# A change to a kernel

A Trainium2 kernel in raw Bass. Each change is traced through the code before it is run; then its result is given, and at the end why.

## The inputs

From the reference program:

~~~python
kernel_name = 'mk_gps_d1_gnn_r8_93bc4c'
~~~

The reference program's inputs, by name, type and shape:

~~~text
x: float32 [6250, 256]
src: int32 [106250]
dst: int32 [106250]
edge_weight: float32 [106250]
edge_weight_n2: float32 [106250]
L0_gnn_weight_low: float32 [256, 256]
L0_gnn_weight_high: float32 [256, 256]
L0_gnn_weight_mlp: float32 [256, 256]
L0_gnn_att_vec_low: float32 [256, 1]
L0_gnn_att_vec_high: float32 [256, 1]
L0_gnn_att_vec_mlp: float32 [256, 1]
L0_gnn_att_vec: float32 [3, 3]
L0_mix_w_qkv: float32 [256, 768]
L0_mix_b_qkv: float32 [768]
L0_mix_kln_g: float32 [32]
L0_mix_kln_b: float32 [32]
L0_mix_vln_g: float32 [32]
L0_mix_vln_b: float32 [32]
L0_mix_w1: float32 [256, 256]
L0_mix_b1: float32 [256]
L0_mix_w2: float32 [256, 256]
L0_mix_b2: float32 [256]
L0_ffn_attention_mask: float32 [8, 1, 1, 512]
L0_ffn_wr: float32 [256, 1]
L0_ffn_br: float32 [1]
L0_ffn_w1: float32 [256, 1024]
L0_ffn_b1: float32 [1024]
L0_ffn_w2: float32 [1024, 256]
L0_ffn_b2: float32 [256]
~~~

## The kernel

This version passes the check below. Parts that the changes do not touch are left out, as marked.

~~~python
from contextlib import ExitStack
import concourse.bass as bass
from concourse import mybir
F32 = mybir.dt.float32
F16 = mybir.dt.float16
I32 = mybir.dt.int32
U16 = mybir.dt.uint16
BF16 = mybir.dt.bfloat16
ALU = mybir.AluOpType
ACT = mybir.ActivationFunctionType
# ... lines 11 to 17 stand in the diff
GS = 10
# ... lines 19 to 26 stand in the diff
    return bass.ds(start, size)
def wait(eng, sem, value):
    if isinstance(value, int) and value <= 0:
        return
    eng.wait_ge(sem, value)
def build(nc, a, out):
    N, D = a["x"].shape
    E = a["src"].shape[0]
    HID = a["L0_ffn_w1"].shape[1]
    T = -(-N // P)
    TAIL = N - (T - 1) * P
    NB = 2 * T
    KD = D // P
    KF = HID // P
    HEADS, HC = 8, 32
    G = -(-E // (P * BB))
# ... lines 43 to 46 left out
    UNITS = GC // 2
    STEPS = PR * UNITS
    CAP = 2 * STEPS
    CHUNKS = G * STEPS
# ... lines 51 to 58 stand in the diff
    EARLY = 3
    Q = T // 2
    NW = 27
    FOUR = 4
    NQ = -(-T // FOUR)
# ... lines 64 to 70 stand in the diff
        sems = {}
        def S(name):
            if name not in sems:
                sems[name] = ctx.enter_context(nc.semaphore(name))
            return sems[name]
# ... lines 76 to 78 left out
        arena_a = sb("arena", [P, AW])
        def place_at(at, shape, dt=F32):
            n = 1
            for m in shape[1:]:
                n *= m
            width = n if dt in (F32, I32) else -(-n // 2)
            assert at + width <= AW, (at, shape)
            flat = arena_a[0:shape[0], at:at + width]
            if dt != F32:
                flat = flat.bitcast(dt)
            if len(shape) == 2:
                return flat
            names = "abcd"[:len(shape) - 1]
            return flat.rearrange(f"p ({' '.join(names)}) -> p {' '.join(names)}", **dict(zip(names, shape[1:])))
        class Region:
            def __init__(self, at):
                self.at = at
            def take(self, shape, dt=F32):
                t = place_at(self.at, shape, dt)
                n = 1
                for m in shape[1:]:
                    n *= m
                self.at += n if dt in (F32, I32) else -(-n // 2)
                return t
        base = sb("base", [P, T * D])
        side = sb("side", [P, T * D])
# ... lines 105 to 107 left out
        MIXED = r1.at
# ... lines 109 to 119 left out
        SORTED = r1.at
        oh = r1.take([P, BB, NB], BF16)
        prod = r1.take([P, BB, NB + GS], F16)
# ... lines 123 to 126 left out
        diag = r1.take([P, NB])
        rankf = r1.take([P, GROUPS * NB], F16)
        stage_rec = r1.take([P, 2, GC * 4])
        iota_q = r1.take([P, STEPS], U16)
        r2 = Region(MIXED)
        w1f = r2.take([P, KD, HID])
        w2f = r2.take([P, KF, D])
        wlow = r2.take([P, KD, D])
        whigh = r2.take([P, KD, D])
        att_rows = r2.take([P, 2, D])
# ... lines 137 to 144 stand in the diff
        cand = r2.take([P, 15])
        cnt = r2.take([P, 15])
        thr = r2.take([P, 2, 5])
# ... lines 148 to 159 stand in the diff
        def lead_take(where, shape, dt=F32):
            n = 1
            for m in shape[1:]:
                n *= m
            width = n if dt in (F32, I32) else -(-n // 2)
            at = lead[where]
            lead[where] = at + width
            assert lead[where] <= T * D
            flat = (base if where == "base" else side)[0:shape[0], at:at + width]
            if dt != F32:
                flat = flat.bitcast(dt)
            if len(shape) == 2:
                return flat
            names = "abcd"[:len(shape) - 1]
            return flat.rearrange(f"p ({' '.join(names)}) -> p {' '.join(names)}", **dict(zip(names, shape[1:])))
        digit = lead_take("base", [P, 3, SLOTS], I32)
        h12 = lead_take("base", [P, 2, SLOTS], BF16)
        oh2 = lead_take("base", [P, SLOTS * H2], BF16)
        oh1 = lead_take("side", [P, SLOTS * H1], BF16)
        grid = lead_take("base", [P, H1, HG], I32)
        grid_eq = lead_take("base", [P, H1, HG])
        jmask = lead_take("base", [P, HG])
        hmask = lead_take("base", [P, H1])
        spread = lead_take("base", [P, H2, H1, H2])
        hsel = lead_take("base", [P, G * H2, HG])
        hcnt = lead_take("base", [P, G, H2])
        cnt_i = lead_take("base", [P, G], I32)
        cnt_b = lead_take("base", [P, G], I32)
# ... lines 188 to 196 left out
        ddi = lead_take("base", [P, G], I32)
        dlo = lead_take("base", [P, G], I32)
        pclip = lead_take("side", [1, NR])
        pint = lead_take("side", [1, NR], I32)
        ptab = lead_take("side", [1, NR], I32)
        pparts = lead_take("side", [1, 3, T], I32)
        halfdiff = lead_take("side", [P, P])
        wqkv = lead_take("side", [P, KD, 3 * D])
        bqkv = lead_take("side", [P, 3 * D])
        wkv = lead_take("side", [P, KD, 2 * D])
        wq = lead_take("side", [P, KD, D])
        bkv = lead_take("side", [P, 2 * D])
        bkv3 = lead_take("side", [P, 2 * D], BF16)
        row32 = lead_take("side", [P, P], I32)
# ... lines 211 to 220 left out
        before = sb("before", [P, P], BF16)
# ... lines 222 to 239 left out
        packed = sb("packed", [1, T], I32)
# ... lines 241 to 265 left out
        here_nodes = sb("here_nodes", [P, 2, BK])
        sg = sb("sg", [P, 8, 3])
        nr = sb("nr", [P, 8])
        nri = sb("nri", [P, 2], I32)
# ... lines 270 to 276 left out
        bank = [ctx.enter_context(nc.psum_tensor(f"bank{i}", [P, 512], F32)) for i in range(8)]
        psT = bank[2].rearrange("p (k u n) -> p k u n", k=KD, u=2)
        KVB = (3, 4, 6, 7)
        RANKS = GROUPS * NB
        DEST = 320
        block = ctx.enter_context(nc.Block())
        def schedule(eng, slot):
            for n in range(2):
                slot(n, n, n, n + 1, n - 1, None, None)
            with eng.Fori(1, 5) as it:
                for par in range(2):
                    n = 2 * it + par
                    slot(n, par, n, n + 1, n - 1, None, None)
            for n in range(10, MIX + 2):
                slot(n, n % 2, n if n < NQ else None, n + 1 if n + 1 < NQ else None, n - 1 if n - 1 < NQ else None,
                     n - MIX if n >= MIX else None, n - MIX - 1 if n > MIX else None)
            with eng.Fori(8, 12) as it:
                for par in range(2):
                    n = 2 * it + par
                    slot(n, par, None, None, None, n - MIX, n - MIX - 1)
            for n in range(24, G):
                slot(n, n % 2, None, None, None, n - MIX if n - MIX < NQ else None, n - MIX - 1)
        def tiles_of(a):
# ... lines 300 to 319 stand in the diff
            stage(2, True, True, True, False)
            with eng.Fori(3, T) as i:
                stage(i, True, True, True, True)
# ... lines 323 to 327 left out
        def quad_rows(dram, a):
            v = dram[ds(a * FOUR * P, FOUR * P), :] if not isinstance(a, int) else dram[a * FOUR * P:(a + 1) * FOUR * P, :]
# ... lines 330 to 334 left out
        def _(sp):
            sp.wait_ge(S("raw_padded"), 3)
            for k, name in ((0, "src"), (3, "dst"), (1, "edge_weight"), (2, "edge_weight_n2")):
                v = a[name]
                dst = raw[:, k, :].bitcast(I32) if k in (0, 3) else raw[:, k, :]
                sem = S("src_loaded") if k == 0 else S("raw_loaded")
                with nc.allow_non_contiguous_dma(reason="the few edges beyond whole columns"):
# ... lines 342 to 344 left out
            sp.dma_start(bqkv[:, :], a["L0_mix_b_qkv"].rearrange("(o n) -> o n", o=1).to_broadcast([P, 3 * D])).then_inc(S("qkv_loaded"), 16)
            def load_x(a, par):
                wait(sp, S("xn_ready"), a - 1)
                sp.sem_inc(S("sp_tick"), 1)
# ... lines 349 to 353 left out
            def store_xn(a):
                sp.wait_ge(S("xn_ready"), a + 1)
                sp.sem_inc(S("sp_tick"), 1)
# ... lines 357 to 362 left out
            cols = dict(reason="biases by partition")
            sp.dma_start(att_mlp[:, :], a["L0_gnn_att_vec_mlp"].rearrange("d o -> o d").to_broadcast([P, D])).then_inc(S("w_loaded"), 16)
            sp.dma_start(br[:, :], a["L0_ffn_br"].rearrange("(o n) -> o n", o=1).to_broadcast([P, 1])).then_inc(S("w_loaded"), 16)
            sp.dma_start(att9[:, :], a["L0_gnn_att_vec"].rearrange("(o a) b -> o (a b)", o=1).to_broadcast([P, 9])).then_inc(S("w_loaded"), 16)
            for r, t in ((a["L0_mix_vln_g"], gam_v), (a["L0_mix_vln_b"], bet_v)):
                sp.dma_start(t[:, :], r.rearrange("(o n) -> o n", o=1).to_broadcast([P, HC])).then_inc(S("w_loaded"), 16)
            with nc.allow_non_contiguous_dma(**cols):
# ... lines 370 to 381 left out
            sp.dma_start(b2m[:, :], a["L0_mix_b2"].rearrange("(o n) -> o n", o=1).to_broadcast([P, D])).then_inc(S("w_loaded"), 16)
# ... lines 383 to 385 left out
            with sp.Fori(1, 5) as it:
                for par in range(2):
                    store_xn(2 * it + par)
                    load_x(2 * it + par + 2, par)
# ... lines 390 to 395 left out
            def load_mix(a, par):
                wait(sp, S("l3_ready"), a - 1)
                sp.sem_inc(S("sp_tick"), 1)
                one = tiles_of(a) == 1
                if one:
# ... lines 401 to 404 left out
                sp.sem_inc(S("sp_tick"), 1)
                wait(sp, S("mxt_done"), 2 * a)
                sp.sem_inc(S("sp_tick"), 1)
                if one:
# ... lines 409 to 413 left out
            with sp.Fori(1, 6) as it:
                for par in range(2):
                    load_mix(2 * it + par, par)
# ... lines 417 to 421 left out
            sp.dma_start(x1[:, :], a["L0_ffn_b2"].rearrange("(o n) -> o n", o=1).to_broadcast([P, D])).then_inc(S("b2f_loaded"), 16)
            for k, name in enumerate(("L0_gnn_att_vec_low", "L0_gnn_att_vec_high")):
                sp.dma_start(att_rows[:, k, :], a[name].rearrange("d o -> o d").to_broadcast([P, D])).then_inc(S("rows_loaded"), 16)
            sp.dma_start(wr[:, :], a["L0_ffn_wr"].rearrange("d o -> o d").to_broadcast([P, D])).then_inc(S("rows_loaded"), 16)
# ... lines 426 to 444 stand in the diff
            relay(0, 0)
            relay(0, 1)
            with sp.Fori(1, COLS // RR) as kk:
                relay(kk, 0)
                relay(kk, 1)
            for u in range(-(-(COLS % RR) // GR)):
                relay(COLS // RR, u, min(GR, COLS % RR - u * GR))
# ... lines 452 to 460 left out
        def _(pool):
            def const(ins):
                ins.then_inc(S("const"), 1)
            pool.memset(raw[:, 0, :].bitcast(I32)[:, FULL:SLOTS], NB * BK).then_inc(S("raw_padded"), 1)
            pool.memset(raw[:, 3, :].bitcast(I32)[:, FULL:SLOTS], 0).then_inc(S("raw_padded"), 1)
            pool.memset(raw[:, 1:3, FULL:SLOTS], 0.0).then_inc(S("raw_padded"), 1)
            const(pool.iota(grid[:, :, :], pattern=[[HG, H1], [1, HG]], base=0, channel_multiplier=-1))
# ... lines 468 to 491 left out
            def scatter(g, par):
                pool.wait_ge(S("rec_staged"), g + 1)
                pool.sem_inc(S("pool_tick"), 1)
                pool.wait_ge(S("idx_ready"), g + 1)
                pool.sem_inc(S("pool_tick"), 1)
                for u in range(UNITS):
                    pool.indirect_dma_start(
                        rec_dram, bass.IndirectOffsetOnAxis(ap=idx[0:PR, par, u:u + 1], axis=0),
                        stage_rec[0:PR, par, u * 8:(u + 1) * 8], None).then_inc(S(f"scattered{par}"), 16)
            with pool.Fori(0, G // 2) as it:
                scatter(2 * it, 0)
                scatter(2 * it + 1, 1)
            pool.wait_ge(S("xn_stored"), 16 * NQ)
            pool.wait_ge(S("mix_read"), NQ)
            pool.wait_ge(S("l3_ready"), NQ)
            def gather(kk, columns=RR):
                for v in range(columns):
# ... lines 509 to 521 stand in the diff
            gather(COLS // RR, COLS % RR)
            pool.wait_ge(S("w_ready"), T)
            pool.affine_select(out=wkey[:, T - 1:T], in_=wall[:, T - 1:T], compare_op=ALU.is_ge, fill=SENTINEL,
                               base=TAIL - 1, pattern=[[0, 1]], channel_multiplier=-1).then_inc(S("w_masked"), 1)
        @block.vector
        def _(dve):
            chain = [0]
            def step(ins, do_wait=True):
                chain[0] += 1
                ins.then_inc(S("dve_step"), 1)
                if do_wait:
                    dve.wait_ge(S("dve_step"), chain[0])
            dve.wait_ge(S("raw_padded"), 3)
            dve.wait_ge(S("src_loaded"), 16 * 2)
            src_i = raw[:, 0, :].bitcast(I32)
            step(dve.tensor_scalar(digit[:, 0, :], src_i, 6, None, ALU.logical_shift_right), False)
            step(dve.tensor_scalar(digit[:, 1, :], src_i, 9, None, ALU.logical_shift_right), False)
            step(dve.tensor_scalar(digit[:, 2, :], src_i, 6, H2 - 1, ALU.logical_shift_right, ALU.bitwise_and))
            step(dve.tensor_copy(h12[:, 0, :], digit[:, 1, :]), False)
            step(dve.tensor_copy(h12[:, 1, :], digit[:, 2, :]))
            for k, (o, w) in enumerate(((oh1, H1), (oh2, H2))):
# ... lines 543 to 552 left out
            for k in range(H2):
                w = H1 if k < NB - (H1 - 1) * H2 else H1 - 1
                step(dve.tensor_copy(spread[:, k, 0:w, k], hmask[:, 0:w]), False)
            step(dve.tensor_scalar(neg98[:, :], ident[:, NB:NB + 1], -1.0, None, ALU.mult), False)
            step(dve.tensor_copy(iota32[:, :], row32[:, :]), False)
            step(dve.tensor_copy(bkt[:, :], digit[:, 0, :]))
            step(dve.tensor_tensor(earlier[:, :, :], iota_b[:, 0:GS].unsqueeze(2).to_broadcast([P, GS, GS]),
                                   iota_b[:, 0:GS].unsqueeze(1).to_broadcast([P, GS, GS]), ALU.is_gt), False)
            step(dve.tensor_scalar(nbase[:, :], ramp[:, 0:NB], float(BK), None, ALU.mult), False)
            step(dve.tensor_copy(io64[:, :], ramp[:, 0:BK]), False)
            dve.wait_ge(S("raw_loaded"), 16 * 6)
            step(dve.tensor_copy(raw[:, 0, :], src_i), False)
            step(dve.tensor_copy(raw[:, 3, :], raw[:, 3, :].bitcast(I32)))
            step(dve.scalar_tensor_tensor(raw[:, 0, FULL:SLOTS], bkt[:, FULL:SLOTS], float(NB), raw[:, 0, FULL:SLOTS],
                                          ALU.is_lt, ALU.mult), False)
            M = H1 * HG
            PER = 10
            dve.wait_ge(S("hist_done"), 1)
            for n in range(0, G, PER):
                w = min(PER, G - n) * H2
                step(dve.tensor_tensor(hsel[0:M, n * H2:n * H2 + w, :],
                                       bank[2 + n // PER][0:M, 0:w * HG].rearrange("p (b j) -> p b j", j=HG),
                                       jmask[0:M, :].unsqueeze(1).to_broadcast([M, w, HG]), ALU.mult))
# ... lines 576 to 591 left out
            dve.wait_ge(S("gstart_ready"), 1)
            step(dve.tensor_copy(gstart[0:NR, :], bank[6][0:NR, 64:65]))
            dve.scalar_tensor_tensor(delta[0:NR, :], excl[0:NR, :], gstart[0:NR, 0:1], lposs[0:NR, :],
                                     ALU.add, ALU.subtract).then_inc(S("delta_ready"), 1)
# ... lines 596 to 605 stand in the diff
            step(dve.tensor_copy(ddi[0:NR, :], bank[7][0:NR, 0:G]))
            step(dve.tensor_scalar(dlo[0:NR, :], ddi[0:NR, :], 255, None, ALU.bitwise_and))
            step(dve.tensor_tensor(dig[0:NR, :, 0], ddi[0:NR, :], dlo[0:NR, :], ALU.subtract), False)
            step(dve.tensor_copy(dig[0:NR, :, 1], dlo[0:NR, :]))
# ... lines 610 to 612 left out
            def one_hot(g):
                dve.tensor_scalar(diag[0:NB, :], ident[0:NB, 0:NB], lpo[0:NB, ds(g, 1)], None, ALU.mult)
                for s in range(GROUPS):
                    ins = dve.tensor_tensor(oh[:, s * GS:(s + 1) * GS, :], bkt[:, ds(g * BB + s * GS, GS)].unsqueeze(2).to_broadcast([P, GS, NB]),
                                            iota_b[:, 0:NB].unsqueeze(1).to_broadcast([P, GS, NB]), ALU.is_equal)
                ins.then_inc(S("oh_ready"), 1)
            def find_ties(g):
                b = bkt3[:, ds(g * GROUPS, GROUPS), :]
                dve.tensor_tensor(same4, b.unsqueeze(3).to_broadcast([P, GROUPS, GS, GS]),
                                  b.unsqueeze(2).to_broadcast([P, GROUPS, GS, GS]), ALU.is_equal).then_inc(S("same_set"), 1)
                dve.wait_ge(S("same_set"), g + 1)
                dve.tensor_tensor(prod4[:, :, :, NB:NB + GS], same4, earlier[:, :, :].unsqueeze(1).to_broadcast([P, GROUPS, GS, GS]),
                                  ALU.mult).then_inc(S("ties_set"), 1)
            def pick_rank(g):
                dve.wait_ge(S("rank_copied"), g + 1)
                dve.tensor_tensor(prod4[:, :, :, 0:NB], oh[:, :, :].rearrange("p (s j) b -> p s j b", s=GROUPS),
                                  rankf[:, :].rearrange("p (s b) -> p s b", s=GROUPS).unsqueeze(2).to_broadcast([P, GROUPS, GS, NB]),
                                  ALU.mult).then_inc(S("prod_set"), 1)
            def place(g, par):
                dve.wait_ge(S("prod_set"), g + 1)
                dve.wait_ge(S("ties_set"), g + 1)
                with nc.allow_low_precision(reason="whole numbers below 2 ** 13"):
# ... lines 635 to 638 left out
                if not (isinstance(g, int) and g < 2):
                    dve.wait_ge(S("quot_ready"), GROUPS * g - GROUPS)
                dve.tensor_tensor(p32[:, par, :], posi[:, :], gci[:, :], ALU.subtract).then_inc(S("pos_ready"), 1)
            def cells(g):
                dve.tensor_tensor(cell[:, :, :], gci[:, :].unsqueeze(2).to_broadcast([P, BB, GC]),
                                  ramp[:, 0:GC].unsqueeze(1).to_broadcast([P, BB, GC]), ALU.is_equal).then_inc(S("cell_hot"), 1)
            def cell_records(g):
                dve.wait_ge(S("cell_hot"), g + 1)
                wait(dve, S("quot_used"), GROUPS * g)
                for s in range(GROUPS):
                    t = slice(s * GS, (s + 1) * GS)
                    dve.tensor_tensor(cellrec[:, t, :].rearrange("p t (f c) -> p t f c", f=4),
                                      cell[:, t, :].unsqueeze(2).to_broadcast([P, GS, 4, GC]),
                                      raw[:, :, ds(g * BB + s * GS, GS)].rearrange("p f t -> p t f").unsqueeze(3).to_broadcast([P, GS, 4, GC]),
                                      ALU.mult).then_inc(S("cellrec_ready"), 1)
            def step_mask(g):
                wait(dve, S("dest_done"), g)
                dve.tensor_scalar(steps[0:NT, :], iota_q[0:NT, :], lq[0:NT, ds(g, 1)], None, ALU.is_ge).then_inc(S("steps_set"), 1)
            def destinations(g, par):
                dve.wait_ge(S("dest_done"), g + 1)
                if not (isinstance(g, int) and g < 2):
# ... lines 660 to 693 left out
            def ln_moments(a, par):
# ... lines 695 to 699 left out
                dve.sem_inc(S("dve_tick"), 1)
# ... lines 701 to 738 left out
            def mix_out(a, par):
# ... lines 740 to 749 left out
                dve.tensor_tensor(xl[:, par, 0:m, :], side[:, ds(FOUR * a * D, m * D)].rearrange("p (t d) -> p t d", d=D),
                                  att_mlp[:, :].unsqueeze(1).to_broadcast([P, m, D]), ALU.mult).then_inc(S("l3_prod"), 1)
                dve.wait_ge(S("l3_prod"), a + 1)
                dve.tensor_reduce(l3[:, ds(FOUR * a, m)], xl[:, par, 0:m, :], AX.X, ALU.add).then_inc(S("l3_ready"), 1)
            def slot(g, par, kv, ln, post, mix, mixed):
                more = not (isinstance(g, int) and g == G - 1)
# ... lines 756 to 776 left out
                if isinstance(g, int) and g == NQ:
                    fold_w1()
                if more:
# ... lines 780 to 782 left out
                if more:
                    find_ties(g + 1)
                step_mask(g)
            def fold_kv():
# ... lines 787 to 795 left out
                gv = gam_v[:, :].unsqueeze(1).to_broadcast([P, nh, HC])
                bv1 = bet_v[:, :].unsqueeze(1).to_broadcast([P, P // HC, HC])
# ... lines 798 to 800 left out
                step(dve.tensor_scalar(kv_row[:, KD:2 * KD], bet_k[:, 0:1].to_broadcast([P, KD]), float(N), None, ALU.mult))
# ... lines 802 to 827 left out
            ln_moments(0, 0)
            ln_apply(0, 0)
            schedule(dve, slot)
# ... lines 831 to 858 stand in the diff
                    ins.then_inc(S("pa"), 1)
                    dve.wait_ge(S("pa"), n0 + k)
                dve.tensor_copy(lg[:, 2:3], l3[:, ds(i, 1)])
# ... lines 862 to 867 left out
                nxt(dve.scalar_tensor_tensor(att_prod[:, :, :], sg[:, 0, :].unsqueeze(1).to_broadcast([P, 3, 3]), 1.0, att_neg[:, :, :],
# ... lines 869 to 879 left out
                nxt(dve.scalar_tensor_tensor(x1[:, :], lh[:, 0:D], sg[:, 1, 0:1], base[:, ds(i * D, D)], ALU.mult, ALU.add), 8)
                dve.scalar_tensor_tensor(ybuf[:, :], lh[:, D:2 * D], sg[:, 1, 1:2], x1[:, :], ALU.mult, ALU.add).then_inc(S("lh_used"), 1)
                dve.wait_ge(S("lh_used"), i + 1)
                nxt(dve.scalar_tensor_tensor(x1[:, :], side[:, ds(i * D, D)], sg[:, 1, 2:3], ybuf[:, :], ALU.mult, ALU.add), 9)
                nxt(dve.bn_stats(st6[:, :], x1[:, :]), 10)
                dve.sem_inc(S("dve_tick"), 1)
# ... lines 886 to 888 left out
                nxt(dve.tensor_scalar(nri[:, 0:1], nr[:, 0:1].bitcast(I32), 1, None, ALU.logical_shift_right), 13)
                dve.tensor_scalar(nri[:, 1:2], nri[:, 0:1], -1.0, float(0x5F3759DF), ALU.mult, ALU.add).then_inc(S("x1_guess"), 1)
            def post_b(i):
# ... lines 892 to 895 left out
                dve.tensor_tensor(base[:, ds(i * D, D)], x1[:, :], x2n[:, :], ALU.add)
                dve.tensor_tensor_reduce(out=ybuf[:, :], in0=x2n[:, :], in1=wr[:, :], scale=1.0, scalar=0.0,
                                         op0=ALU.mult, op1=ALU.add, accum_out=nr[:, 5:6]).then_inc(S("w_sum"), 1)
                dve.wait_ge(S("w_sum"), i + 1)
                dve.tensor_scalar(wall[:, ds(i, 1)], nr[:, 5:6], br[:, 0:1], None, ALU.add).then_inc(S("w_ready"), 1)
                dve.wait_ge(S("w_ready"), i + 1)
# ... lines 902 to 922 stand in the diff
            wb = wkey[:, :].bitcast(I32)
            step(dve.tensor_scalar(keyi[:, 0, :], wb, 31, -2147483648, ALU.arith_shift_right, ALU.bitwise_or))
            step(dve.tensor_tensor(keyi[:, 1, :], wb, keyi[:, 0, :], ALU.bitwise_xor))
            step(dve.tensor_scalar(keyi[:, 2, :], keyi[:, 1, :], 16, None, ALU.logical_shift_right), False)
# ... lines 927 to 932 left out
            for part in range(2):
                key = keyf[:, 0 if part == 0 else 2, :]
                for r in range(4):
                    unit = float(16 ** (3 - r))
                    step(dve.tensor_scalar(cand[:, :], iota15[:, :], unit, thr[:, part, r:r + 1], ALU.mult, ALU.add))
                    step(dve.tensor_tensor(cmpb[:, :, :], key.unsqueeze(1).to_broadcast([P, 15, T]),
                                           cand[:, :].unsqueeze(2).to_broadcast([P, 15, T]), ALU.is_ge))
                    dve.tensor_reduce(cnt[:, :], cmpb[:, :, :], AX.X, ALU.add).then_inc(S("cnt_ready"), 1)
# ... lines 941 to 944 left out
                    step(dve.tensor_scalar(thr[:, part, r + 1:r + 2], kc[:, 15:16], unit, thr[:, part, r:r + 1], ALU.mult, ALU.add))
                if part == 0:
# ... lines 947 to 968 left out
            with dve.Fori(0, T) as i:
                dve.scalar_tensor_tensor(base[:, ds(i * D, D)], side[:, ds(i * D, D)], mask[:, ds(i, 1)],
                                         base[:, ds(i * D, D)], ALU.mult, ALU.add).then_inc(S("out_ready"), 1)
        @block.scalar
        def _(act):
            def quotients(g, s, par):
                at = (par + s) % 2
# ... lines 976 to 987 left out
            def stage_records(g, par):
# ... lines 989 to 994 left out
                act.activation(staged[:, :, 3:4].bitcast(I32), moved[:, :, 3:4], ACT.Copy).then_inc(S("rec_staged"), 1)
            def copy_xt(a, pr, n, done, ready):
                act.wait_ge(S(done), 2 * a + pr + 1)
                act.activation(xt[:, pr, :, 0:n, :], psT[:, :, 0:n, :], ACT.Copy).then_inc(S(ready), 1)
# ... lines 999 to 1021 left out
            def relu_mlp(a, pr, n):
                act.wait_ge(S("mlp_psum"), 2 * a + pr + 1)
                act.activation(side[:, ds((FOUR * a + 2 * pr) * D, n * D)], bank[5][:, 0:n * D], ACT.Relu).then_inc(S("mlp_ready"), 1)
            def slot(g, par, kv, ln, post, mix, mixed):
                more = not (isinstance(g, int) and g == G - 1)
# ... lines 1027 to 1064 left out
            def gelu(i, part):
                act.wait_ge(S("f1_psum"), 2 * i + part + 1)
# ... lines 1067 to 1069 left out
            def stage(i, here, before1, before2, before3):
                if before1:
                    act.wait_ge(S("acc_b"), i)
# ... lines 1073 to 1083 left out
                if before2:
                    act.wait_ge(S("xt_psum"), i - 1)
                    act.activation(x2t[:, :, :].rearrange("p k n -> p (k n)"), bank[6][:, 0:D], ACT.Copy).then_inc(S("x2t_ready"), 1)
                if here:
                    act.wait_ge(S("acc_a"), i + 1)
# ... lines 1089 to 1106 left out
                if before3:
                    act.wait_ge(S("y_psum"), i - 2)
                    act.wait_ge(S("w_ready"), i - 2)
                    act.activation(side[:, ds((i - 3) * D, D)], bank[7][:, 0:D], ACT.Copy, scale=wall[:, ds(i - 3, 1)]).then_inc(S("y_ready"), 1)
# ... lines 1111 to 1115 left out
        def _(pe):
            def mm(out_, lhsT, rhs, start, stop, **kw):
                return pe.matmul(out_, lhsT, rhs, start=start, stop=stop, **kw)
# ... lines 1119 to 1121 left out
            pe.wait_ge(S("digits_ready"), H1 + H2)
# ... lines 1123 to 1134 left out
            mm(bank[6][0:NR, 32:32 + G], before_f[0:NR, 0:NR], runs[0:NR, :], True, True).then_inc(S("lpos_ready"), 1)
            pe.wait_ge(S("totals_ready"), 1)
            mm(bank[6][0:NR, 64:65], before_f[0:NR, 0:NR], incl[0:NR, G - 1:G], True, True)
            mm(bank[6][0:1, 128:128 + NR], incl[0:NR, G - 1:G], before_f[0:NR, 0:NR], True, True).then_inc(S("gstart_ready"), 1)
            pe.wait_ge(S("delta_ready"), 1)
            mm(bank[7][0:NR, 0:G], halfdiff[0:NR, 0:NR], delta[0:NR, :], True, True).then_inc(S("diff_ready"), 1)
# ... lines 1141 to 1153 left out
            def chunk_dests(g):
                pe.wait_ge(S("steps_set"), g + 1)
                pe.wait_ge(S("rank_copied"), G if isinstance(g, int) and g == G - 1 else g + 2)
# ... lines 1157 to 1173 left out
            def transposes(a, pr, n, done, ready):
                wait(pe, S(ready), 2 * a + pr)
# ... lines 1176 to 1178 left out
                ins.then_inc(S(done), 1)
# ... lines 1180 to 1243 left out
            def kv_tail():
                add_kv(NQ - 1, 0, TAIL)
                W = D + 2 * KD
                mm(bank[5][:, 0:W], zero_b[:, 0:P], zero_b[:, 0:W], False, True, skip_group_check=True).then_inc(S("kv_summed"), 1)
            def slot(g, par, kv, ln, post, mix, mixed):
                more = not (isinstance(g, int) and g == G - 1)
                no_batch = isinstance(g, int) and g == 0
# ... lines 1251 to 1269 left out
                if isinstance(g, int) and g == NQ:
# ... lines 1271 to 1275 left out
                if post is not None and not (isinstance(g, int) and g == NQ):
# ... lines 1277 to 1295 left out
                if more:
                    ranks(g + 1)
            schedule(pe, slot)
            permute(G - 1, 1, 1)
            permute(G - 1, 2, 1)
            chunk_dests(G - 1)
# ... lines 1302 to 1316 stand in the diff
                    for k in range(KD):
                        ins = mm(bank[4 + part][:, (f % 4) * P:(f % 4 + 1) * P], w1f[:, k, f * P:(f + 1) * P], x2t[:, k, :],
                                 k == 0, k == KD - 1)
                return ins
            def down(lo, hi):
                for f in range(lo, hi):
                    ins = mm(bank[7][:, 0:D], fh[:, f, :], w2f[:, f, :], False, f == KF - 1)
# ... lines 1324 to 1330 stand in the diff
                        for h in range(2):
                            ins = pe.transpose(bank[2][:, k * D + h * P:k * D + (h + 1) * P], agg[:, h, k * P:(k + 1) * P], ident[:, :])
                    ins.then_inc(S("at_psum"), 1)
                if before3:
                    wait(pe, S("y_ready"), i - 3)
                    mm(bank[7][:, 0:D], ones_b[0:65, :], b2f3[0:65, :], True, False)
# ... lines 1337 to 1342 left out
                if before1:
                    pe.wait_ge(S("aggt_ready"), i)
                    wait(pe, S("lh_ready"), i - 1)
                    for v, w in enumerate((wlow, whigh)):
                        for k in range(KD):
                            ins = mm(bank[3][:, v * D:(v + 1) * D], aggt[:, k, v, :], w[:, k, :], k == 0, k == KD - 1)
# ... lines 1349 to 1355 stand in the diff
                    pe.wait_ge(S("x2t_ready"), i - 1)
                    for part in range(2):
# ... lines 1358 to 1366 stand in the diff
            def search_early():
                for r in range(EARLY):
                    count_total(r)
# ... lines 1370 to 1373 left out
            mm(bank[0][:, 64:64 + T], before[:, :], eqb[:, :], True, True)
            mm(bank[0][:, 128:128 + T], ones_b[:, :], eqb[:, :], True, True)
            mm(bank[0][:, 200:201], ones_f[:, :], kc[:, 1:2], True, True).then_inc(S("eq_done"), 1)
_INS = ["x", "src", "dst", "edge_weight", "edge_weight_n2",
# ... lines 1378 to 1396 left out
~~~

## The check

Each version is built for the chip and then run in the instruction-level simulator with its race detector on. The run must end, and the outputs must be finite and agree with the reference within bounds. A version can fail by a data race, a semaphore race, a deadlock, NaN or inf, wrong values, a read of memory that it has not written, or a refusal by the build. The simulator fills memory that was never written with NaN and refuses most reads of bytes that still belong to an earlier tile. The race detector takes semaphore waits and drains, with what follows from them, as order. Queue order serves between TensorE's matmuls and transposes, except in the row-tile case below; on another engine it does not order a compute instruction's write after an earlier compute instruction's read, whatever the distance. It also counts as data races, when nothing orders them, two engines on one PSUM bank and 32-partition quadrant, reads included; two matmuls from different row tiles of one tiling mode into one bank and quadrant; and two Pool instructions in which different Q7 cores both read or both write the same 16 partitions, the cores being counted from each operand's start partition. A wait on an engine's compute instruction covers its earlier compute instructions. Most reads of SBUF or PSUM bytes last written under another tensor's name are refused, padding included.

## Change 1, to the kernel above

~~~diff
--- before.py
+++ after.py
@@ -11,7 +11,7 @@
 AX = mybir.AxisListType
 P = 128
 BK = 64
-HALF = 8
+HALF = 16
 H1, H2 = 13, 8
 HG = 6
 BB = 30
@@ -19,8 +19,8 @@
 GROUPS = BB // GS
 GC = 32
 OFF = 2016
-GR = 16
-RR = 32
+GR = 32
+RR = 64
 EPS = 1e-5
 SENTINEL = -3.0e38
 def ds(start, size):
@@ -51,8 +51,8 @@
     NT = NB + 1
     NR = H1 * H2
     COLS = 2 * -(-(E + NB * G) // (2 * P))
-    PAIRS = COLS // 2
-    PBITS = (PAIRS - 1).bit_length()
+    CBITS = (COLS - 1).bit_length()
+    SEL = 12
     NG = -(-COLS // HALF)
     SCAT = 16 * UNITS
     KEEP = max(1, int(0.5 * N)) - 1
@@ -64,7 +64,7 @@
     MIX = NQ + 1
     assert D == 256 and HID == 1024 and T == 49 and NB < NT <= NR and G % 2 == 0 and G == 28
     assert BB * P + NB <= PR * GC and T == FOUR * (NQ - 1) + 1 and G == 2 * MIX and BB * P + NB - OFF <= 2048 and OFF % GC == 0 and BB % HG == 0 and FULL < SLOTS
-    assert CHUNKS * 2 < 2 ** 17 and NG * HALF * P // 2 <= CHUNKS and (COLS - GR) % 2 == 0 and (NB * BK) // (BK * H2) < H1
+    assert CHUNKS * 2 < 2 ** 17 and 3 * CBITS < 31 and GR > 4 and NG * HALF * P // 2 <= CHUNKS and (COLS - GR) % 2 == 0 and (NB * BK) // (BK * H2) < H1
     xn_dram = nc.dram_tensor("xn_rows", (N, D), F32).ap()
     rec_dram = nc.dram_tensor("sorted_records", (CHUNKS, 8), F32).ap()
     with ExitStack() as ctx:
@@ -137,8 +137,8 @@
         wr = r2.take([P, D])
         x1 = r2.take([P, D])
         x2n = r2.take([P, D])
-        cmpb = r2.take([P, 15, T])
         rring = r2.take([P, RR, 4])
+        x2t = r2.take([P, KD, P])
         wkey = r2.take([P, T])
         keyi = r2.take([P, 4, T], I32)
         keyf = r2.take([P, 4, T])
@@ -148,12 +148,12 @@
         mask = r2.take([P, T])
         assert r2.at <= SORTED
         r2 = Region(SORTED)
+        cmpb = place_at(SORTED, [P, 15, T])
         gring = r2.take([P, GR, D])
-        msel = r2.take([P, 4, P])
+        msel = r2.take([P, SEL, P])
         agg = r2.take([P, 2, D])
         aggt = r2.take([P, KD, 2, P])
         lh = r2.take([P, 2 * D])
-        x2t = r2.take([P, KD, P])
         lg_prod = r2.take([P, 2, D])
         fh = r2.take([P, KF, P])
         lead = {"base": 0, "side": 0}
@@ -300,20 +300,22 @@
             return 1 if isinstance(a, int) and a == NQ - 1 else FOUR
         def pairs_of(a):
             return ((0, 1),) if tiles_of(a) == 1 else ((0, 2), (1, 2))
-        def pair_ranges(eng, i):
-            v = eng.value_load(packed[0:1, ds(i, 1)], min_val=0, max_val=2 ** (3 * PBITS) - 1)
-            one = 2 ** PBITS
-            return [eng.snap(e, min_val=0, max_val=PAIRS - 1) for e in (v % one, (v // one) % one, v // (one * one))]
-        def bucket_pairs(eng, lo, hi, body):
-            body(lo, 0, True)
-            more = eng.snap(hi - lo, min_val=0, max_val=PAIRS - 1)
-            twos = eng.snap(more // 2, min_val=0, max_val=PAIRS // 2)
-            with eng.If(twos > 0):
-                with eng.Fori(0, twos) as t:
-                    body(lo + 2 * t + 1, 1, False)
-                    body(lo + 2 * t + 2, 0, False)
+        def col_ranges(eng, i):
+            v = eng.value_load(packed[0:1, ds(i, 1)], min_val=0, max_val=2 ** (3 * CBITS) - 1)
+            one = 2 ** CBITS
+            return [eng.snap(e, min_val=0, max_val=COLS - 1) for e in (v % one, (v // one) % one, v // (one * one))]
+        def bucket_cols(eng, lo, hi, side, body):
+            body(lo, 1, 8 + 2 * side, True)
+            more = eng.snap(hi - lo, min_val=0, max_val=COLS - 1)
+            fours = eng.snap(more // 4, min_val=0, max_val=COLS // 4)
+            with eng.If(fours > 0):
+                with eng.Fori(0, fours) as t:
+                    body(lo + 4 * t + 1, 2, 4 * side, False)
+                    body(lo + 4 * t + 3, 2, 4 * side + 2, False)
+            with eng.If(more % 4 > 1):
+                body(lo + 4 * fours + 1, 2, 4 * side, False)
             with eng.If(more % 2 > 0):
-                body(hi, 1, False)
+                body(hi, 1, 9 + 2 * side, False)
         def pipeline(eng, stage, before_end=None):
             stage(0, True, False, False, False)
             stage(1, True, True, False, False)
@@ -426,19 +428,19 @@
             for par in range(2):
                 sp.wait_ge(S(f"scattered{par}"), SCAT * (G // 2))
             def load_records(group, ring):
-                src = rec_dram[ds(group * (P * HALF // 2), P * HALF // 2), :] if not isinstance(group, int) else \
-                    rec_dram[group * P * HALF // 2:(group + 1) * P * HALF // 2, :]
-                sp.dma_start(rring[:, ring * HALF:(ring + 1) * HALF, :].rearrange("p (t c) f -> p t (c f)", c=2),
-                             src.rearrange("(t p) f -> p t f", p=P)).then_inc(S(f"records{ring}"), 16)
+                flat = rec_dram.rearrange("c (h f) -> (c h) f", f=4)
+                src = flat[ds(group * (P * HALF), P * HALF), :] if not isinstance(group, int) else flat[group * P * HALF:(group + 1) * P * HALF, :]
+                with nc.allow_non_contiguous_dma(reason="one record to a partition"):
+                    sp.dma_start(rring[:, ring * HALF:(ring + 1) * HALF, :], src.rearrange("(t p) f -> p t f", p=P)).then_inc(S(f"records{ring}"), 16)
             for r in range(4):
                 load_records(r, r)
             def relay(kk, u, columns=GR):
                 k = 2 * kk + u
-                for j in range(columns):
-                    sp.wait_ge(S(f"gathered{j}"), 16 * k + 16)
-                    sp.sem_inc(S("g_ready"), 1)
-                    if j == GR // 2 - 1 and not (isinstance(k, int) and k == 0):
-                        sp.wait_ge(S("pair_free"), 8 * k + 1)
+                for j in range(columns // 2):
+                    sp.wait_ge(S(f"gathered{j}"), 32 * k + 32)
+                    sp.sem_inc(S("g_ready"), 2)
+                    if j == GR // 4 - 1 and not (isinstance(k, int) and k == 0):
+                        sp.wait_ge(S("col_free"), GR * k + 2)
                         for v in range(2):
                             if not (isinstance(k, int) and 2 * k + 2 + v >= NG):
                                 load_records(2 * k + 2 + v, 2 * (1 - u) + v)
@@ -509,13 +511,13 @@
                     if v % HALF == 0:
                         pool.wait_ge(S(f"records{v // HALF}"), 16 * kk + 16)
                         pool.sem_inc(S("pool_tick"), 1)
-                    free = 16 * kk + v // 2 - GR // 2 + 2
-                    if v % 2 == 0 and not (isinstance(free, int) and free <= 1):
-                        pool.wait_ge(S("pair_free"), free)
+                    free = RR * kk + v + 1 - GR + 4
+                    if v % 2 == 0 and not (isinstance(free, int) and free <= 0):
+                        pool.wait_ge(S("col_free"), free)
                         pool.sem_inc(S("pool_tick"), 1)
                     pool.indirect_dma_start(
                         gring[:, v % GR, :], None, xn_dram,
-                        bass.IndirectOffsetOnAxis(ap=rring[:, v, 3:4].bitcast(I32), axis=0)).then_inc(S(f"gathered{v % GR}"), 16)
+                        bass.IndirectOffsetOnAxis(ap=rring[:, v, 3:4].bitcast(I32), axis=0)).then_inc(S(f"gathered{v % GR // 2}"), 16)
             gather(0)
             with pool.Fori(1, COLS // RR) as kk:
                 gather(kk)
@@ -596,10 +598,10 @@
             step(dve.tensor_copy(pclip[:, :], bank[6][0:1, 128:128 + NR]))
             step(dve.memset(pclip[:, NB:NR], float(COLS * P - 1)))
             step(dve.tensor_copy(pint[:, :], pclip[:, :]))
-            step(dve.tensor_scalar(ptab[:, :], pint[:, :], 8, None, ALU.logical_shift_right))
+            step(dve.tensor_scalar(ptab[:, :], pint[:, :], 7, None, ALU.logical_shift_right))
             for k in range(3):
                 part = ptab[:, k:k + 2 * T].rearrange("p (t u) -> p t u", u=2)[:, :, 0]
-                step(dve.tensor_scalar(pparts[:, k, :], part, PBITS * k, None, ALU.logical_shift_left))
+                step(dve.tensor_scalar(pparts[:, k, :], part, CBITS * k, None, ALU.logical_shift_left))
             step(dve.tensor_tensor(packed[:, :], pparts[:, 0, :], pparts[:, 1, :], ALU.bitwise_or))
             dve.tensor_tensor(packed[:, :], packed[:, :], pparts[:, 2, :], ALU.bitwise_or).then_inc(S("ptab_ready"), 1)
             dve.wait_ge(S("diff_ready"), 1)
@@ -831,28 +833,29 @@
             destinations(G - 1, 1)
             dve.wait_ge(S("ptab_ready"), 1)
             dve.wait_ge(S("rows_loaded"), 16 * 3)
-            def select(b, pair, k, first):
-                it = dve.snap(pair + b)
-                gathered = dve.snap(2 * pair + 2)
-                at = dve.snap((pair % (RR // 2)) * 8)
+            def select(b, col, n, at_slot, first):
+                it = dve.snap(col + b)
+                gathered = dve.snap(col + n)
+                at = dve.snap((col % RR) * 4)
                 flat = rring[:, :, :].rearrange("p s f -> p (s f)")
-                free = dve.snap(2 * it + 2 if first else 2 * it)
+                free = dve.snap(it + 2 if first else it + 1)
                 dve.wait_ge(S("g_ready"), gathered)
                 dve.wait_ge(S("sel_used"), free)
-                for j in range(2):
-                    dve.scalar_tensor_tensor(msel[:, 2 * k + j, :].rearrange("p (v n) -> p v n", v=2), here_nodes[:, :, :],
-                                             flat[:, ds(at + 4 * j, 1)],
-                                             flat[:, ds(at + 4 * j + 1, 2)].unsqueeze(2).to_broadcast([P, 2, BK]),
+                for j in range(n):
+                    a_j = at if j == 0 else dve.snap(((col + j) % RR) * 4)
+                    dve.scalar_tensor_tensor(msel[:, at_slot + j, :].rearrange("p (v n) -> p v n", v=2), here_nodes[:, :, :],
+                                             flat[:, ds(a_j, 1)],
+                                             flat[:, ds(a_j + 1, 2)].unsqueeze(2).to_broadcast([P, 2, BK]),
                                              ALU.is_equal, ALU.mult).then_inc(S("sel_ready"), 1)
                 if not first:
-                    dve.sem_inc(S("pair_free"), 1)
-            def bucket(b, lo, hi):
+                    dve.sem_inc(S("col_free"), n)
+            def bucket(b, lo, hi, side_of):
                 if not (isinstance(b, int) and b == 0):
-                    dve.wait_ge(S("sel_ready"), 2 * (lo + b) + 2)
+                    dve.wait_ge(S("sel_ready"), lo + b + 1)
                 dve.tensor_scalar(here_nodes[:, :, :], io64[:, :].unsqueeze(1).to_broadcast([P, 2, BK]), nbase[:, ds(b, 1)], None,
                                   ALU.add).then_inc(S("nodes_set"), 1)
                 dve.wait_ge(S("nodes_set"), b + 1)
-                bucket_pairs(dve, lo, hi, lambda pair, k, first: select(b, pair, k, first))
+                bucket_cols(dve, lo, hi, side_of, lambda col, n, slot, first: select(b, col, n, slot, first))
             def post_a(i):
                 n0 = 13 * i
                 def nxt(ins, k):
@@ -902,21 +905,21 @@
             def stage(i, here, before1, before2, before3):
                 if here:
                     dve.sem_inc(S("dve_tick"), 1)
-                    lo, mid, hi = pair_ranges(dve, i)
+                    lo, mid, hi = col_ranges(dve, i)
                 if before2:
                     post_b(i - 2)
                 if here:
-                    bucket(2 * i, lo, mid)
+                    bucket(2 * i, lo, mid, 0)
                 if before1:
                     post_a(i - 1)
                 if here:
-                    bucket(2 * i + 1, mid, hi)
+                    bucket(2 * i + 1, mid, hi, 1)
             dve.wait_ge(S("b2f_loaded"), 16)
             three_parts(b2f3[:, :], x1[:, :], x2n[:, :], ybuf[:, 0:D // 2].bitcast(BF16))
             dve.sem_inc(S("b2f_ready"), 1)
             step(dve.tensor_scalar(att_neg[:, :, :], att9[:, :].rearrange("p (a b) -> p b a", a=3), -1.0 / 12.0, None, ALU.mult))
             step(dve.memset(const_1_5[:, :], 1.5))
-            dve.sem_inc(S("sel_ready"), 2)
+            dve.sem_inc(S("sel_ready"), 1)
             pipeline(dve, stage)
             step(dve.tensor_copy(wkey[:, 0:T - 1], wall[:, 0:T - 1]))
             dve.wait_ge(S("w_masked"), 1)
@@ -1302,15 +1305,16 @@
             pe.wait_ge(S("ptab_ready"), 1)
             pe.wait_ge(S("ffn_loaded"), 16 * 4)
             pe.wait_ge(S("rec_staged"), G)
-            def sum_pair(b, pair, k, first, acc):
-                ready = pe.snap(2 * (pair + b) + 2)
-                at = (pair % (GR // 2)) * (2 * D)
-                gathered = [gring[:, :, :].rearrange("p s d -> p (s d)")[:, ds(at + j * D, D)] for j in range(2)]
-                for j in range(2):
+            def sum_cols(b, col, n, at_slot, first, acc):
+                ready = pe.snap(col + b + 1)
+                gathered = [pe.snap(((col + j) % GR) * D) for j in range(n)]
+                rows = gring[:, :, :].rearrange("p s d -> p (s d)")
+                for j in range(n):
                     pe.wait_ge(S("sel_ready"), ready + j + 1)
-                    mm(acc[:, 0:D], msel[:, 2 * k + j, :], gathered[j], first and j == 0, False, skip_group_check=True).then_inc(S("sel_used"), 1)
-            def bucket(b, lo, hi, acc, done):
-                bucket_pairs(pe, lo, hi, lambda pair, k, first: sum_pair(b, pair, k, first, acc))
+                    mm(acc[:, 0:D], msel[:, at_slot + j, :], rows[:, ds(gathered[j], D)], first and j == 0, False,
+                       skip_group_check=True).then_inc(S("sel_used"), 1)
+            def bucket(b, lo, hi, side_of, acc, done):
+                bucket_cols(pe, lo, hi, side_of, lambda col, n, slot, first: sum_cols(b, col, n, slot, first, acc))
                 mm(acc[:, 0:1], zero_b[:, 0:P], zero_b[:, 0:1], False, True, skip_group_check=True).then_inc(S(done), 1)
             def up(part):
                 for f in range(part * KF // 2, (part + 1) * KF // 2):
@@ -1324,7 +1328,7 @@
                 return ins
             def stage(i, here, before1, before2, before3):
                 if here:
-                    lo, mid, hi = pair_ranges(pe, i)
+                    lo, mid, hi = col_ranges(pe, i)
                 if before1:
                     pe.wait_ge(S("agg_b"), i)
                     for k in range(KD):
@@ -1349,7 +1353,7 @@
                     ins.then_inc(S("lh_psum"), 1)
                 if here:
                     wait(pe, S("agg_a"), i)
-                    bucket(2 * i, lo, mid, bank[0], "acc_a")
+                    bucket(2 * i, lo, mid, 0, bank[0], "acc_a")
                 if before3:
                     down(0, KF).then_inc(S("y_psum"), 1)
                 if before2:
@@ -1358,9 +1362,9 @@
                         up(part).then_inc(S("f1_psum"), 1)
                 if here:
                     wait(pe, S("agg_b"), i)
-                    bucket(2 * i + 1, mid, hi, bank[1], "acc_b")
+                    bucket(2 * i + 1, mid, hi, 1, bank[1], "acc_b")
             pe.wait_ge(S("b2f_ready"), 1)
-            pe.sem_inc(S("sel_used"), 2)
+            pe.sem_inc(S("sel_used"), 3)
             def count_total(r):
                 pe.wait_ge(S("cnt_ready"), r + 1)
                 mm(bank[0][:, 0:15], ones_f[:, :], cnt[:, :], True, True).then_inc(S("cnt_total"), 1)
~~~

### Trace

1. Hunks in order.
- `HALF` 8→16: columns per record load, `NG`.
- `GR` 16→32, `RR` 32→64: sizes of `gring`, `rring`.
- `CBITS`, `SEL = 12` replace `PAIRS`, `PBITS`.
- The assert gains `3 * CBITS < 31` and `GR > 4`.
- `cmpb` leaves the region at `MIXED`; `x2t` enters it.
- `cmpb` aliases `gring` at `SORTED`; `msel` has 12 slots; `x2t` leaves.
- `col_ranges`, `bucket_cols`: bodies of 1 or 2 columns with slot numbers.
- SP: one record per partition per column; `relay` waits on `gathered{j}` and `col_free`.
- Pool: `col_free` wait; two gathers per `gathered` semaphore.
- `ptab` shift 7, packing by `CBITS`.
- DVE `select`, `bucket`: `g_ready`, `sel_used`, `sel_ready`, `col_free`.
- DVE `stage`; `sel_ready` seed 1.
- PE `sum_cols`, `bucket`, `stage` into `bank[0]`, `bank[1]`; `sel_used` seed 3.

2. Constants and layout. `G == 28` puts E in 103681..107520; `NB * G` = 2744, so `COLS` is 832..862 and `CBITS` = 10, 30 < 31. `PR * GC >= 3938` gives `PR >= 124`, `CHUNKS >= 55552`, above 54·16·64 = 55296. Record r now lands in column r>>7, partition r%128, matching the shift of 7. The memset `COLS * P - 1` makes the last `hi` equal `COLS - 1`, so every column is consumed.

3. Space. The region at `MIXED` changes by −735 + 128 + 256 words and shrinks. The one at `SORTED` grows by 4096 + 1024 − 256 = 4864 words, 19456 B. `AW` is left out, so the total cannot be formed. The register budget for the extra `snap` calls is not printed either.

4. Counting. Adjacent buckets share a boundary column, so the item number is `it = col + b`. After DVE item m, `sel_ready` = m+2; PE waits `ready + j + 1` = it+j+2, exactly its item. `bucket` waits `lo + b + 1`, which is item lo+b−1, the last reader of `here_nodes`. After PE item m, `sel_used` = m+4. A first body waits `it + 2`, covering items ≤ it−2; other bodies wait `it + 1`, covering items ≤ it−3.

5. Can a `msel` slot be overwritten while PE reads it? Slot `8 + 2*side` was last used two buckets back, at item ≤ it−2: covered. Slots `4*side`, +1 were used at it−4, it−3 on the previous trip, likewise +2, +3 and the `more % 4 > 1` body. Across buckets, a pair at x, x+1 is followed by two first items, so the next pair on that side starts at x+4 or later. Slot `9 + 2*side` at x returns at x+3 or later. Every reuse falls within the wait.

6. What does `col_free` prove? `dve.sem_inc(S("col_free"), n)` brings it to F = col+n−1. It is a sequencer increment; the Trainium skill, "PSUM — Partial Sum Buffer", states that such an increment waits only for dispatch of earlier engine instructions, not their completion. It therefore carries only the waits before it: items ≤ it−3, that is columns ≤ col−3. With n = 2, col = F−1, so columns ≤ F−4 are finished on PE and, through `sel_ready`, on DVE.

7. `gring` reuse. Gathers c and c+1 (c even) overwrite columns c−32, c−31 and wait `free` = c+1−32+4 = c−27. F−4 = c−31: exact. At c = 32, F = 5 covers columns 0 and 1; at c = 830, F = 803 covers 799. At c = 28 the wait for 1 needs only `g_ready >= 3`, which `relay(0, 0)` gives with no `col_free` wait.

8. `gathered{j}`. Columns 32k+2j and 32k+2j+1 add 32 together and SP waits `32 * k + 32`. Can round k+1 fill that count? Its gather waits on `col_free`, which follows the DVE's `g_ready` wait for later columns, which follows SP's wait on round k. No such mix arises. `COLS` is even, so tail rounds are whole pairs.

9. `rring` reuse. At `j == 7` of round k, SP waits `col_free >= GR * k + 2` and loads groups 2k+2, 2k+3 into rings `2*(1-u)+v`. For k = 1: groups 4, 5 into rings 0, 1, overwriting columns 0..31. In general columns 32k−32..32k−1 are overwritten. Pool's index reads of them lie behind SP's `gathered` waits. Are the DVE reads `flat[:, ds(a_j, 1)]` of column 32k−1 finished? By step 6, F = 32k+2 proves only columns ≤ 32k−2.

By hand, k = 1, a bucket with lo = 28, hi = 36: first body column 28; t = 0 bodies (29, 30) and (31, 32); t = 1 body (33, 34). `col_free` goes 30, 32, 34. The body at col 33 waits `sel_used >= it + 1`, covering column 30, then increments to 34 and releases SP's wait for 34. The `scalar_tensor_tensor` reading slot 31 of `rring` is item it−2, and no wait before that increment covers it. The DMA into ring 1 (slots 16..31) writes those bytes.

Does another chain order them? SP's `gathered7` wait follows a Pool wait of only 32k−13. `bucket`'s `sel_ready` wait covers it only when column 32k−1 lies in an earlier bucket, that is lo = 32k. With odd lo the count steps 32k+1 → 32k+3 from col 32k+2, covering 32k−1. So the gap opens whenever lo is even and the bucket spans 32k−1..32k+2. In the passing code `8 * k + 1` proved pairs ≤ 8k−1, an exact fit; the new constant is one short. Buckets average about 9 columns and about 25 rounds load records, so several rounds should meet this case.

10. Hang? SP stops at `g_ready` = 32k+16 needing `col_free` = 32k+2, which DVE reaches with columns ≤ 32k+3. Pool's `records{v // HALF}` wait at `16 * kk + 16` matches one load per ring per kk, issued half a round earlier. Pool runs at most 27 columns ahead and a body needs 2. Progress holds through the tail, where loads at or past `NG` are skipped.

11. Moved tiles. All live in `arena`, so no foreign name is read. `cmpb` is written after `pipeline(dve, stage)`; the gathers lie behind `g_ready`, and the waits linking PE's last `gring` read to `post_a` are left out. `x2t` is written by ScalarE after `xt_psum` and read after `x2t_ready`; the lines retiring the earlier tenants at `MIXED` are left out. The record DMA has 2048 runs of 16 B, far below 65,535 per engine.

12. Weighing. A build refusal would come first, but it depends on the unprinted `AW` and register budget, and no printed line shows one. The printed fault is step 9: an SP record load into `rring` unordered after the DVE read of column 32k−1. It depends on bucket boundaries, yet has many chances and sits in the edge-sum phase, before the `cmpb` alias is used. The forecast is a data race on `rring`.

Verdict before the run: it fails with a data race (chance of passing: 12 in 100).

### Result

The version failed with a data race.

~~~text
RaceCondition: Single-core race (core 0)
WRITE(arena) without proper synchronization with prior op READ(arena) which is DVE instruction #1857, but this WRITE is only synchronized with DVE instructions through #1856. The current op is SDMA packets on HWDGE queue of SP (qSPDynamicHW) engines 0,1,2,3,4,5,6,7,8,9,10,11,12,13,14,15 (#120 on engine 0).
Prior Instruction I-4650 : DVE TensorScalarPtr out=[dt.float32@arena_set+20548:[[24440, 128], [1, 128]]] in=[dt.float32@here_nodes_set:[[128, 128], [1, 128]], dt.float32@arena_set:R[DVE_tmp_4659][[24440, 128], [1, 1]], dt.float32@arena_set:R[DVE_tmp_4665][[24440, 128], [1, 2], [0, 64]]] op0=AluOpType.is_equal reverse0=False op1=AluOpType.mult reverse1=False apply_transpose=False is_tensor_scalar_addr=False is_scalar_tensor_tensor=True is_tensor_tensor_scan=False negate_second_output=False  update:S[sel_ready]++1
Current Instruction I-381 :  SP DMACopy out=[dt.float32@arena_set+10372:[[24440, 128], [4, 16], [1, 4]], R64[SP_bcreg0_lo:SP_bcreg0_hi]] in=[dt.float32@sorted_records_set:R[SP_tmp_379][[4, 128], [512, 16], [1, 4]], R64[SP_bcreg0_lo:SP_bcreg0_hi]] queue=qSPDynamicHW mode=Copy oob_is_err=True cce_op=AluOpType.bypass single_packet=False ant_dge_precooked=True  update:S[records3]+=16
~~~

## Why change 1 failed

Another version passed the same check. Against the failing version:

~~~diff
--- before.py
+++ after.py
@@ -313,7 +313,7 @@
                     body(lo + 4 * t + 1, 2, 4 * side, False)
                     body(lo + 4 * t + 3, 2, 4 * side + 2, False)
             with eng.If(more % 4 > 1):
-                body(lo + 4 * fours + 1, 2, 4 * side, False)
+                body(lo + (more & (2 ** CBITS - 4)) + 1, 2, 4 * side, False)
             with eng.If(more % 2 > 0):
                 body(hi, 1, 9 + 2 * side, False)
         def pipeline(eng, stage, before_end=None):
@@ -440,7 +440,7 @@
                     sp.wait_ge(S(f"gathered{j}"), 32 * k + 32)
                     sp.sem_inc(S("g_ready"), 2)
                     if j == GR // 4 - 1 and not (isinstance(k, int) and k == 0):
-                        sp.wait_ge(S("col_free"), GR * k + 2)
+                        sp.wait_ge(S("col_free"), GR * k + 4)
                         for v in range(2):
                             if not (isinstance(k, int) and 2 * k + 2 + v >= NG):
                                 load_records(2 * k + 2 + v, 2 * (1 - u) + v)
~~~

In `relay`, `sp.wait_ge(S("col_free"), GR * k + 2)` releases `load_records`, which overwrites the `rring` slots of columns 32k−32..32k−1. `col_free` is raised by `dve.sem_inc(S("col_free"), n)`. The Trainium skill, "PSUM — Partial Sum Buffer", states that a sequencer increment waits for dispatch of earlier instructions, not their completion, so it carries only the waits before it.

By the code, a non-first body waits `sel_used >= it + 1` with seed 3, which covers columns up to col−3. In a bucket that began before column 32k, the two-column body at col 32k+1 lifts the count to 32k+2 while covering only 32k−2. The `scalar_tensor_tensor` reading column 32k−1 stays unordered. The message agrees: the DMA is ordered through #1856 and the read is #1857. `records3` means ring 3, slots 48..63, so k is even; the read is likely slot 63.

In the original kernel, `8 * k + 1` followed a `sel_used` wait covering pairs up to 8k−1, an exact fit. The repair `GR * k + 4` is reached only by a body at col 32k+3 or later, covering column 32k. It adds real order and cures the fault; the other changed line, `more & (2 ** CBITS - 4)`, gives the same number as `4 * fours`.

On a chip nothing orders this DMA write after the read either; whether timing lets it corrupt a record is not run.

The trace in hindsight. Steps 6 and 9 decided it, by the right cause; the message shows the ring 3 case rather than the ring 1 example. Two details were false. Step 9, "lies in an earlier bucket, that is lo = 32k": lo = 32k+1 qualifies too. Step 10, "at most 27 columns ahead": the odd column c+1 has no wait of its own, so it is 28 ahead of `col_free`. Steps 3, 11 and 12 rested on left-out lines. The failing version built and ran, which settles space and registers. The passing version keeps the moved `cmpb` and `x2t`, which settles those doubts for the checker only. The trace named no second fault.

To carry over. When a ring's granularity, body size or semaphore seed changes and a `sem_inc` frees the slots, recount which reads the waits before that increment cover, and compare the result with the last slot each consumer of that semaphore overwrites.
